# A change to a kernel

A Trainium2 kernel in Tile for eight cores. Each change is traced through the code before it is run; then its result is given, and at the end why.

## The inputs

From the reference program:

~~~python
kernel_name = 'mk_seq_postln_d1_jaxref_r8_8682ca'
_drawn_inputs = setup_float32
def setup_float32(seed: int=0):
    np.random.seed(seed)
    _w = jnp.asarray
    def _L0_attn_setup():
        import jax, jax.numpy as jnp
        import numpy as np
        import math
        B, T, E = (1, 256, 128)
        H = 16
        D = E // H
        L = 64
        key = jax.random.key(0)
        ks = jax.random.split(key, 7)
        s = lambda fan: 1.0 / math.sqrt(fan)
        return {'hidden_states': jax.random.normal(ks[0], (B, T, E), dtype=jnp.float32), 'Wq': jax.random.normal(ks[1], (E, E), dtype=jnp.float32) * s(E), 'Wk_down': jax.random.normal(ks[2], (L, E), dtype=jnp.float32) * s(E), 'Wv_down': jax.random.normal(ks[3], (L, E), dtype=jnp.float32) * s(E), 'q_to_latent': jax.random.normal(ks[4], (H, D, L), dtype=jnp.float32) * s(D), 'v_up': jax.random.normal(ks[5], (H, L, D), dtype=jnp.float32) * s(L), 'Wout': jax.random.normal(ks[6], (E, E), dtype=jnp.float32) * s(E)}
    _L0_attn_in = _L0_attn_setup()
    def _L0_ffn_setup():
        import jax, jax.numpy as jnp
        import numpy as np
        B, S, D = (4, 256, 128)
        E, H, TOP_K = (8, 256, 2)
        key = jax.random.key(0)
        k_x, k_g, k_w1, k_w2, k_w3 = jax.random.split(key, 5)
        s_d = 1.0 / np.sqrt(D)
        s_h = 1.0 / np.sqrt(H)
        return {'x': jax.random.normal(k_x, (B, S, D), dtype=jnp.float32), 'w_gate': jax.random.normal(k_g, (D, E), dtype=jnp.float32) * s_d, 'w1': jax.random.normal(k_w1, (E, D, H), dtype=jnp.float32) * s_d, 'w3': jax.random.normal(k_w3, (E, D, H), dtype=jnp.float32) * s_d, 'w2': jax.random.normal(k_w2, (E, H, D), dtype=jnp.float32) * s_h}
    _L0_ffn_in = _L0_ffn_setup()
    _d = {'L0_attn_hidden_states': _L0_attn_in['hidden_states'], 'L0_attn_Wq': _L0_attn_in['Wq'], 'L0_attn_Wk_down': _L0_attn_in['Wk_down'], 'L0_attn_Wv_down': _L0_attn_in['Wv_down'], 'L0_attn_q_to_latent': _L0_attn_in['q_to_latent'], 'L0_attn_v_up': _L0_attn_in['v_up'], 'L0_attn_Wout': _L0_attn_in['Wout'], 'L0_ffn_w_gate': _L0_ffn_in['w_gate'], 'L0_ffn_w1': _L0_ffn_in['w1'], 'L0_ffn_w3': _L0_ffn_in['w3'], 'L0_ffn_w2': _L0_ffn_in['w2']}
    _x0 = _d['L0_attn_hidden_states']
    _d['L0_attn_hidden_states'] = jax.random.normal(jax.random.fold_in(jax.random.key(0), 1), (16, 512, 128), dtype=_x0.dtype)
    del _x0
    return _d
def setup_float32(seed=0):
    import zlib
    import numpy as np
    out = dict(_drawn_inputs(seed))
    spreads = {}
    factors = {}
    for name, (base, spread) in spreads.items():
        noise = np.random.default_rng([zlib.crc32(name.encode()), seed]).standard_normal(out[name].shape)
        drawn = base * np.exp(spread * noise) if base else spread * noise
        out[name] = jnp.asarray(drawn.astype(out[name].dtype))
    for name, factor in factors.items():
        out[name] = (out[name] * factor).astype(out[name].dtype)
    return out
def setup_inputs():
    return {k: jnp.asarray(v).astype(jnp.bfloat16) for k, v in setup_float32(0).items()}
~~~

## The kernel

This version passes the check below.

~~~python
import concourse.bass as bass
import concourse.tile as tile
from concourse import mybir
BF = mybir.dt.bfloat16
F32 = mybir.dt.float32
ACT = mybir.ActivationFunctionType
ALU = mybir.AluOpType
GROUPS = [list(range(8))]
NB = 2
T = 512
H = 16
NE = 8
def input_shard_spec():
    return {"L0_attn_hidden_states": (("core_a", "core_b", "hbm"), None, None)}
def kernel(tc, ins, outs):
    nc = tc.nc
    hs = ins["L0_attn_hidden_states"]
    out = outs[0]
    with (
        tc.sbuf_pool(name="const", bufs=1) as cp,
        tc.sbuf_pool(name="work", bufs=3) as wp,
        tc.psum_pool(name="acc", bufs=1) as ap,
    ):
        warm = cp.tile([128, 512], BF, name="warm")
        nc.vector.memset(warm[:], 0.0)
        wact = cp.tile([128, 1], F32, name="wact")
        nc.scalar.activation(wact[:], warm[:, 0:1], ACT.Exp)
        identb = cp.tile([128, 128], BF, name="identb")
        nc.gpsimd.memset(identb[:], 1.0)
        nc.gpsimd.affine_select(identb[:], identb[:], pattern=[[-1, 128]], compare_op=ALU.is_equal, fill=0.0, base=0, channel_multiplier=1)
        q2l = cp.tile([128, 64], BF, name="q2l")
        nc.sync.dma_start(out=q2l[:], in_=ins["L0_attn_q_to_latent"].rearrange("h d l -> (h d) l"))
        x = [cp.tile([128, 4, 128], BF, name=f"x{b}") for b in range(NB)]
        nc.sync.dma_start(out=x[0][:].rearrange("p (f j) e -> p f j e", f=2), in_=hs[0].rearrange("(f p j) e -> p f j e", f=2, j=2))
        wkd = cp.tile([64, 128], BF, name="wkd")
        nc.sync.dma_start(out=wkd[:], in_=ins["L0_attn_Wk_down"][:, :])
        wq = cp.tile([128, 128], BF, name="wq")
        nc.sync.dma_start(out=wq[:], in_=ins["L0_attn_Wq"][:, :])
        wvd = cp.tile([64, 128], BF, name="wvd")
        nc.sync.dma_start(out=wvd[:], in_=ins["L0_attn_Wv_down"][:, :])
        vup = cp.tile([64, 16, 8], BF, name="vup")
        nc.sync.dma_start(out=vup[:], in_=ins["L0_attn_v_up"].rearrange("h l d -> l h d"))
        nc.sync.dma_start(out=x[1][:].rearrange("p (f j) e -> p f j e", f=2), in_=hs[1].rearrange("(f p j) e -> p f j e", f=2, j=2))
        wout = cp.tile([128, 128], BF, name="wout")
        nc.sync.dma_start(out=wout[:], in_=ins["L0_attn_Wout"][:, :])
        wgb = cp.tile([128, 8], BF, name="wgb")
        nc.sync.dma_start(out=wgb[:], in_=ins["L0_ffn_w_gate"][:, :])
        w1 = cp.tile([128, NE, 256], BF, name="w1")
        nc.sync.dma_start(out=w1[:], in_=ins["L0_ffn_w1"].rearrange("e d h -> d e h"))
        w3 = cp.tile([128, NE, 256], BF, name="w3")
        nc.sync.dma_start(out=w3[:], in_=ins["L0_ffn_w3"].rearrange("e d h -> d e h"))
        w2 = cp.tile([128, NE, 2, 128], BF, name="w2")
        nc.sync.dma_start(out=w2[:], in_=ins["L0_ffn_w2"].rearrange("e (c p) d -> p e c d", p=128))
        hm = cp.tile([128, 16], F32, name="hm")
        nc.gpsimd.memset(hm[:], 1.0)
        nc.gpsimd.affine_select(hm[:], hm[:], pattern=[[-8, 16]], compare_op=ALU.is_ge, fill=0.0, base=0, channel_multiplier=1)
        nc.gpsimd.affine_select(hm[:], hm[:], pattern=[[8, 16]], compare_op=ALU.is_ge, fill=0.0, base=7, channel_multiplier=-1)
        tri = cp.tile([128, 64], BF, name="tri")
        nc.gpsimd.memset(tri[:], 1.0)
        for o in (0, 64):
            nc.gpsimd.affine_select(tri[o : o + 64, :], tri[o : o + 64, :], pattern=[[1, 64]], compare_op=ALU.is_ge, fill=0.0, base=0, channel_multiplier=-1)
        vd = [cp.tile([128, 8, 8, 18], BF, name=f"vd{b}") for b in range(NB)]
        pz = [cp.tile([128, 2, 2, 2, 64], BF, name=f"pz{i}") for i in range(6)]
        xd = [cp.tile([128, 8, 2, 64], BF, name=f"xd{b}") for b in range(NB)]
        def fill_v(b):
            nc.gpsimd.memset(vd[b][:], 0.0)
            nc.gpsimd.memset(vd[b][0:64, :, :, 8:9], 1.0)
            nc.gpsimd.memset(vd[b][64:128, :, :, 17:18], 1.0)
        for t in pz:
            nc.gpsimd.memset(t[:, :, :, 0, :], 0.0)
        fill_v(0)
        km = [cp.tile([128, 8, 8, 2, 64], BF, name=f"km{b}") for b in range(NB)]
        wvT = cp.tile([128, 128], BF, name="wvT")
        wkT = cp.tile([128, 128], BF, name="wkT")
        wqT = cp.tile([128, 128], BF, name="wqT")
        woutT = cp.tile([128, 128], BF, name="woutT")
        wg = cp.tile([128, 8], F32, name="wg")
        q2lT = cp.tile([64, 128], BF, name="q2lT")
        xT = [cp.tile([128, T], BF, name=f"xT{b}") for b in range(NB)]
        qT = [cp.tile([128, T], BF, name=f"qT{b}") for b in range(NB)]
        kT = [cp.tile([128, T], BF, name=f"kT{b}") for b in range(NB)]
        pvt = [cp.tile([128, 4, 128], BF, name=f"pvt{b}") for b in range(NB)]
        x1 = [cp.tile([128, 4, 128], F32, name=f"x1{b}") for b in range(NB)]
        x1T = [cp.tile([128, T], BF, name=f"x1T{b}") for b in range(NB)]
        xg = [cp.tile([128, NE, T], BF, name=f"xg{b}") for b in range(NB)]
        gTs = [[cp.tile([128, 256], BF, name=f"gT{b}{f}") for f in range(2)] for b in range(NB)]
        sel = cp.tile([128, 4, 128], BF, name="sel")
        neghalf = cp.tile([128, 2], F32, name="neghalf")
        identf = cp.tile([128, 128], F32, name="identf")
        iota8 = cp.tile([128, 8], F32, name="iota8")
        pools = {}
        def bank(tag="misc"):
            return ap.tile([128, 512], F32, name=tag)
        def big():
            return pools["big"].tile([128, 1024], F32, name="big")
        def tpose(dst, src, copy, ps):
            r, c = src.shape[0], src.shape[1]
            psb = ps[:].bitcast(BF)
            nc.tensor.transpose(psb[0:c, 0:r], src, identb[0:r, 0:r])
            copy(dst, psb[0:c, 0:r])
        def transpose_x(b, ps):
            psb = ps[:].bitcast(BF)
            for n in range(4):
                nc.tensor.transpose(psb[:, n * 128 : (n + 1) * 128], x[b][:, n, :], identb[:])
            return xT[b][:].rearrange("c (f p j) -> c f p j", f=2, j=2), psb[:, 0:512].rearrange("c (f j p) -> c f p j", f=2, j=2)
        def dup_x(b):
            nc.gpsimd.tensor_copy(xd[b][:], xT[b][:].rearrange("p (m s) -> p m s", m=8).unsqueeze(2).to_broadcast([128, 8, 2, 64]))
        def v_mm(b, half, tag):
            ps = bank(tag)
            for m in range(4):
                nc.tensor.matmul(ps[:, m * 128 : (m + 1) * 128], lhsT=xd[b][:, half * 4 + m, :, :].rearrange("p a s -> p (a s)"), rhs=wvT[:], start=True, stop=True)
            return ps[:].rearrange("p (m q a d) -> p m q a d", m=4, q=8, a=2)
        def v_evac(b, half, src):
            m = slice(half * 4, half * 4 + 4)
            nc.vector.tensor_copy(vd[b][0:64, m, :, 0:8], src[0:64, :, :, 0, :])
            nc.vector.tensor_copy(vd[b][64:128, m, :, 9:17], src[64:128, :, :, 1, :])
        def mask_k(b, q):
            for k in range(2):
                nc.vector.tensor_scalar(km[b][:, q, :, k, :], kT[b][:].rearrange("p (m s) -> p m s", m=8), hm[:, 2 * q + k : 2 * q + k + 1], None, op0=ALU.mult)
        def score(dst, b, q, m, t0, t1):
            nc.tensor.matmul(dst, lhsT=km[b][:, q, m, :, :].rearrange("p k s -> p (k s)"), rhs=qT[b][:, t0:t1], start=True, stop=True)
        def mask(dst, src):
            shape = list(src.shape)
            m = tri[:].unsqueeze(1)
            if len(shape) == 4:
                m = m.unsqueeze(1)
            nc.vector.tensor_tensor(dst, src, m.to_broadcast(shape), op=ALU.mult)
        slot = [0]
        normed = set()
        pvq = []
        late = []
        zn = [0]
        class Part:
            def __init__(self, b, f):
                self.b, self.f, self.acc = b, f, None
            def mm(self, n, q, m, l):
                first = self.acc is None
                if first:
                    self.acc = bank("pv")
                o = self.acc[:, n * 144 + q * 18 : n * 144 + q * 18 + 18]
                nc.tensor.matmul(o, lhsT=l, rhs=vd[self.b][:, m, q, :], start=first, stop=True, skip_group_check=True)
            def normalise(self):
                rs = wp.tile([128, 2, 16], F32, name="rs")
                a4 = self.acc[:, 0:288].rearrange("p (n h d) -> p n h d", n=2, h=16)
                nc.vector.reciprocal(rs[:], a4[:, :, :, 8])
                for n in range(2):
                    nc.vector.tensor_tensor(
                        pvt[self.b][:, 2 * self.f + n, :].rearrange("p (h d) -> p h d", h=16),
                        a4[:, n, :, 0:8],
                        rs[:, n, :].unsqueeze(2).to_broadcast([128, 16, 8]),
                        op=ALU.mult,
                    )
                normed.add((self.b, self.f))
            def zz(self):
                zn[0] += 1
                return pz[zn[0] % 6]
            def pairs01(self, q):
                b, t = self.b, big()
                for i in range(2):
                    score(t[:, i * 256 : i * 256 + 256], b, q + i, 0, 0, 256)
                for i in range(2):
                    o = 512 + i * 256
                    score(t[:, o : o + 192], b, q + i, 1, 64, 256)
                    score(t[:, o + 192 : o + 256], b, q + i, 3, 192, 256)
                a, z = self.expo(t), self.zz()
                def masks():
                    d = a[:, 0:512].rearrange("p (i c s) -> p i c s", i=2, s=64)[:, :, 0, :]
                    mask(d, d)
                    mask(z[:, :, :, 1, :], a[:, 512:1024].rearrange("p (i c s) -> p i c s", i=2, s=64)[:, :, 0:4:3, :])
                l = []
                for i in range(2):
                    o = 512 + i * 256
                    l.append((0, q + i, 0, a[:, i * 256 : i * 256 + 128]))
                    l.append((1, q + i, 0, a[:, i * 256 + 128 : i * 256 + 256]))
                    l.append((0, q + i, 1, self.flat(z, i, 0)))
                    l.append((1, q + i, 1, a[:, o + 64 : o + 192]))
                    l.append((1, q + i, 3, self.flat(z, i, 1)))
                self.after(masks, l)
            def rest0(self):
                self.rest(2, 1, 128)
            def rest1(self):
                self.rest(6, 1, 384)
            def rest(self, m, n, t0):
                b, t = self.b, big()
                for q in range(8):
                    score(t[:, q * 128 : q * 128 + 128], b, q, m, t0, t0 + 128)
                a = self.expo(t)
                def masks():
                    d = a[:].rearrange("p (q c s) -> p q c s", q=8, s=64)[:, :, 0, :]
                    mask(d, d)
                self.after(masks, [(n, q, m, a[:, q * 128 : q * 128 + 128]) for q in range(8)])
            def below1(self, q):
                b, t = self.b, big()
                for m in range(4):
                    score(t[:, m * 256 : m * 256 + 256], b, q, m, 256, 512)
                a = self.expo(t)
                self.after(lambda: None, [(n, q, m, a[:, m * 256 + n * 128 : m * 256 + n * 128 + 128]) for n in range(2) for m in range(4)])
            def pairs1(self, q):
                b, t = self.b, big()
                for i in range(2):
                    o = i * 512
                    score(t[:, o : o + 256], b, q + i, 4, 256, 512)
                    score(t[:, o + 256 : o + 448], b, q + i, 5, 320, 512)
                    score(t[:, o + 448 : o + 512], b, q + i, 7, 448, 512)
                a, z = self.expo(t), self.zz()
                def masks():
                    v = a[:].rearrange("p (i c s) -> p i c s", i=2, s=64)
                    mask(v[:, :, 0, :], v[:, :, 0, :])
                    mask(z[:, :, :, 1, :], v[:, :, 4:8:3, :])
                l = []
                for i in range(2):
                    o = i * 512
                    l.append((0, q + i, 4, a[:, o : o + 128]))
                    l.append((1, q + i, 4, a[:, o + 128 : o + 256]))
                    l.append((0, q + i, 5, self.flat(z, i, 0)))
                    l.append((1, q + i, 5, a[:, o + 320 : o + 448]))
                    l.append((1, q + i, 7, self.flat(z, i, 1)))
                self.after(masks, l)
            def flat(self, z, i, k):
                return z[:, i, k, :, :].rearrange("p a s -> p (a s)")
            def expo(self, t):
                a = wp.tile([128, 1024], BF, name="a", bufs=10)
                last_exp[0] = nc.scalar.activation(a[:], t[:], ACT.Exp, scale=0.125)
                return a
            def after(self, masks, l):
                late.append(masks)
                ready = max(slot[0] + 4, 6)
                for x in l:
                    pvq.append((ready, "mm", lambda x=x: self.mm(*x)))
                end_slot()
            def last(self):
                ready = pvq[-1][0]
                pvq.append((ready, "norm", self.normalise))
                pvq.append((ready, "gap", lambda: None))
        def run_pv(k):
            n = 0
            while pvq and n < k and pvq[0][0] <= slot[0]:
                _, kind, f = pvq[0]
                if kind != "mm" and n:
                    return
                pvq.pop(0)
                f()
                n = n + 1 if kind == "mm" else k
        def run_late(keep):
            while len(late) > keep:
                late.pop(0)()
        free = []
        last_exp = [None]
        order = mybir.DependencyInfo(mybir.DependencyClass.NoSync, mybir.DependencyReason.DATA)
        active = []
        waiting = []
        finished = set()
        def step():
            if waiting and waiting[0][0] in normed and all(free or (slot[0] - f) % 2 == 1 or slot[0] - f >= 13 for f, _, _ in active):
                key, g = waiting.pop(0)
                active.append((slot[0], key, g))
            for t in list(active):
                if next(t[2], "end") == "end":
                    active.remove(t)
                    finished.add(t[1])
        def end_slot():
            step()
            run_pv(12)
            f = todo.pop(slot[0], None)
            if f is not None:
                f()
            run_late(3)
            slot[0] += 1
        todo = {}
        def layernorm(src):
            st = wp.tile([128, 2, 6], F32, name="st")
            mv = wp.tile([128, 2, 2], F32, name="mv")
            rstd = wp.tile([128, 2], F32, name="rstd")
            for i in range(2):
                nc.vector.bn_stats(st[:, i, :], src[:, i, :])
            for i in range(2):
                nc.vector.bn_aggr(mv[:, i, :], st[:, i, :])
            nc.gpsimd.tensor_scalar(rstd[:], mv[:, :, 1], 1e-5, None, op0=ALU.add)
            nc.gpsimd.tensor_tensor(rstd[:], rstd[:], neghalf[:], op=ALU.pow)
            def scale(dst, eng):
                for i in range(2):
                    eng.tensor_scalar(dst[:, i, :], src[:, i, :], mv[:, i, 0:1], rstd[:, i : i + 1], op0=ALU.subtract, op1=ALU.mult)
            return scale
        def post(b, f):
            s2 = slice(2 * f, 2 * f + 2)
            s256 = slice(256 * f, 256 * f + 256)
            psb = bank()[:].bitcast(BF)
            hT = wp.tile([128, 256], BF, name="hT")
            for n in range(2):
                nc.tensor.transpose(psb[:, n * 128 : (n + 1) * 128], pvt[b][:, 2 * f + n, :], identb[:])
            yield
            (nc.scalar.copy if free else nc.vector.tensor_copy)(hT[:], psb[:, 0:256])
            if not free:
                yield
            ps = bank()
            hTj = hT[:].rearrange("c (p j) -> c j p", j=2)
            for j in range(2):
                nc.tensor.matmul(ps[:, j * 128 : (j + 1) * 128], lhsT=hTj[:, j, :], rhs=woutT[:], start=True, stop=True)
            yield
            r = wp.tile([128, 2, 128], F32, name="r")
            nc.vector.tensor_tensor(r[:].rearrange("p n d -> p (n d)"), x[b][:, s2, :].rearrange("p n d -> p (n d)"), ps[:, 0:256], op=ALU.add)
            scale = layernorm(r)
            yield
            yield
            scale(x1[b][:, s2, :], nc.vector)
            yield
            ps = bank()
            for n in range(2):
                nc.tensor.transpose(ps[:, n * 128 : (n + 1) * 128], x1[b][:, 2 * f + n, :], identf[:])
            yield
            x1Tf = wp.tile([128, 256], F32, name="x1Tf")
            nc.vector.tensor_copy(x1Tf[:], ps[:, 0:256])
            (nc.scalar.copy if free else nc.vector.tensor_copy)(x1T[b][:, s256], ps[:, 0:256])
            if not free:
                yield
            ps = bank()
            for n in range(2):
                nc.tensor.matmul(ps[:, n * 8 : (n + 1) * 8], lhsT=x1Tf[:, n * 128 : (n + 1) * 128], rhs=wg[:], start=True, stop=True)
            yield
            lg = wp.tile([128, 2, 8], F32, name="lg")
            nc.vector.tensor_copy(lg[:].rearrange("p n e -> p (n e)"), ps[:, 0:16])
            top = wp.tile([128, 2, 8], F32, name="top")
            ix = wp.tile([128, 2, 8], mybir.dt.uint16, name="ix")
            th = wp.tile([128, 2, 2], F32, name="th2")
            m1 = wp.tile([128, 2, 8], F32, name="m1")
            m2 = wp.tile([128, 2, 8], F32, name="m2")
            g = wp.tile([128, 2, 8], BF, name="g")
            ixf = wp.tile([128, 2, 2], F32, name="ixf")
            for n in range(2):
                nc.vector.max(top[:, n, :], lg[:, n, :])
            nc.vector.tensor_tensor(th[:, :, 0:1], top[:, :, 0:1], top[:, :, 1:2], op=ALU.subtract)
            nc.scalar.activation(th[:, :, 0:1], th[:, :, 0:1], ACT.Tanh, scale=0.5)
            for n in range(2):
                nc.vector.max_index(ix[:, n, :], top[:, n, :], lg[:, n, :])
            nc.vector.tensor_copy(ixf[:], ix[:, :, 0:2])
            nc.vector.tensor_tensor(m1[:], iota8[:].unsqueeze(1).to_broadcast([128, 2, 8]), ixf[:, :, 0:1].to_broadcast([128, 2, 8]), op=ALU.is_equal)
            nc.vector.tensor_tensor(m2[:], iota8[:].unsqueeze(1).to_broadcast([128, 2, 8]), ixf[:, :, 1:2].to_broadcast([128, 2, 8]), op=ALU.is_equal)
            yield
            yield
            nc.vector.tensor_scalar(th[:, :, 1:2], th[:, :, 0:1], -0.5, 0.5, op0=ALU.mult, op1=ALU.add)
            nc.vector.tensor_scalar(th[:, :, 0:1], th[:, :, 0:1], 0.5, 0.5, op0=ALU.mult, op1=ALU.add)
            nc.vector.tensor_tensor(m2[:], m2[:], th[:, :, 1:2].to_broadcast([128, 2, 8]), op=ALU.mult)
            nc.vector.tensor_tensor(m1[:], m1[:], th[:, :, 0:1].to_broadcast([128, 2, 8]), op=ALU.mult)
            nc.vector.tensor_tensor(g[:], m1[:], m2[:], op=ALU.add)
            if not free:
                yield
            psb = bank()[:].bitcast(BF)
            for n in range(2):
                nc.tensor.transpose(psb[0:8, n * 128 : (n + 1) * 128], g[:, n, :], identb[:])
            yield
            gT = gTs[b][f]
            nc.vector.tensor_copy(gT[0:8, :], psb[0:8, 0:256])
            gd = tc.dram_tile([8, 256], BF, name=f"gd{b}{f}")
            nc.sync.dma_start(out=gd[:], in_=gT[0:8, :])
            gb = cp.tile([128, NE, 256], BF, name=f"gb{b}{f}")
            nc.sync.dma_start(out=gb[:], in_=gd[:].partition_broadcast(128))
            if (b, f) == (1, 1):
                for e in range(0, 4, 2):
                    ps = pools["unit"].tile([128, 512], F32, name="unit")
                    for i in range(2):
                        nc.tensor.matmul(ps[:, i * 256 : i * 256 + 256], lhsT=sel[:, e + i, :], rhs=gT[:], start=True, stop=True)
                    nc.vector.tensor_tensor(xg[b][:, e : e + 2, s256], ps[:].rearrange("p (e t) -> p e t", e=2), x1T[b][:, s256].unsqueeze(1).to_broadcast([128, 2, 256]), op=ALU.mult)
                    yield
            else:
                for _ in range(6):
                    yield
            for e in range(4 if (b, f) == (1, 1) else 0, NE, 4):
                eng = nc.gpsimd if (b, f) == (1, 0) or (b, f, e) == (0, 0, 4) else nc.vector
                eng.tensor_tensor(xg[b][:, e : e + 4, s256], gb[:, e : e + 4, :], x1T[b][:, s256].unsqueeze(1).to_broadcast([128, 4, 256]), op=ALU.mult)
                yield
        def up(w, b, f, e, src):
            t = pools["unit"].tile([128, 512], F32, name="unit")
            s = slice(256 * f, 256 * f + 256)
            rhs = src[b][:, s] if w is w1 else src[b][:, e, s]
            for c in range(2):
                nc.tensor.matmul(t[:, c * 256 : (c + 1) * 256], lhsT=w[:, e, c * 128 : (c + 1) * 128], rhs=rhs, start=True, stop=True)
            return t
        def down(y, e, hx):
            for j in range(2):
                for c in range(2):
                    nc.tensor.matmul(y[:, j * 128 : (j + 1) * 128], lhsT=hx[:, c * 256 + j * 128 : c * 256 + j * 128 + 128], rhs=w2[:, e, c, :], start=(e == 0 and c == 0 and j == 0), stop=(e == NE - 1 and c == 1), skip_group_check=True)
        def finish(b, f, y, eng):
            mine = cp.tile([128, 2, 128], BF, name=f"mine{b}{f}")
            every = cp.tile([128, 8, 256], BF, name=f"every{b}{f}")
            r = wp.tile([128, 2, 128], F32, name="r")
            nc.vector.tensor_tensor(r[:].rearrange("p n d -> p (n d)"), x1[b][:, 2 * f : 2 * f + 2, :].rearrange("p n d -> p (n d)"), y[:, 0:256], op=ALU.add)
            scale = layernorm(r)
            yield
            scale(mine, eng)
            with tc.collective(replica_groups=GROUPS, shared_outs=[every[:]], sems=1) as cc:
                (recv,) = cc.sems
                cc.remote_dma_broadcast_einops(every[:], mine[:].rearrange("p n d -> p (n d)"), remote_sem=recv, repeat="R p f -> S p R f")
                cc.wait_inc(recv, 16, acquire=[every[:]])
            nc.sync.dma_start(out=out.rearrange("(r b) (f p j) d -> b f p r (j d)", b=2, f=2, j=2)[b, f], in_=every[:])
        def first():
            fill = bank("pv")
            def keep_warm(n):
                for _ in range(n):
                    nc.tensor.matmul(fill[:, 0:256], lhsT=warm[:, 0:128], rhs=warm[:, 0:256], start=True, stop=True)
            keep_warm(8)
            tpose(q2lT[:], q2l[:], nc.vector.tensor_copy, big())
            keep_warm(3)
            ps = big()
            nc.tensor.matmul(ps[:, 0:128], lhsT=wkd[:], rhs=q2lT[:], start=True, stop=True)
            nc.vector.tensor_copy(wkT[:], ps[:, 0:128])
            dst, src = transpose_x(0, big())
            nc.vector.tensor_copy(dst[:, 0, :, :], src[:, 0, :, :])
            nc.scalar.copy(dst[:, 1, :, :], src[:, 1, :, :])
            dup_x(0)
            tpose(wqT[:], wq[:], nc.scalar.copy, big())
            keep_warm(4)
            ps = big()
            nc.tensor.matmul(ps[:, 0:512], lhsT=wkT[:], rhs=xT[0][:], start=True, stop=True)
            nc.scalar.copy(kT[0][:], ps[:, 0:512])
            ps = big()
            nc.tensor.matmul(ps[:, 0:512], lhsT=wqT[:], rhs=xT[0][:], start=True, stop=True)
            nc.vector.tensor_copy(qT[0][:], ps[:, 0:512])
            for q in range(3):
                mask_k(0, q)
            keep_warm(9)
            for q in range(8):
                nc.gpsimd.memset(km[1][:, q, :, :, :], 0.0)
            def side0():
                ps = bank()
                nc.tensor.matmul(ps[:, 0:128], lhsT=wvd[:], rhs=vup[:].rearrange("l h d -> l (h d)"), start=True, stop=True)
                yield
                nc.vector.tensor_copy(wvT[:], ps[:, 0:128])
                yield
                va, vb = v_mm(0, 0, "misc"), v_mm(0, 1, "pv")
                yield
                v_evac(0, 0, va)
                yield
                v_evac(0, 1, vb)
                fill_v(1)
                dst, src = transpose_x(1, bank())
                yield
                for f in range(2):
                    nc.vector.tensor_copy(dst[:, f, :, :], src[:, f, :, :])
                dup_x(1)
                yield
                ps = bank()
                nc.tensor.matmul(ps[:], lhsT=wkT[:], rhs=xT[1][:], start=True, stop=True)
                yield
                nc.vector.tensor_copy(kT[1][:], ps[:])
                for h in range(H):
                    s8 = slice(8 * h, 8 * h + 8)
                    nc.sync.dma_start(out=km[1][s8, h // 2, :, h % 2, :], in_=kT[1][s8, :].rearrange("p (m s) -> p m s", m=8))
                yield
                ps = bank()
                nc.tensor.matmul(ps[:], lhsT=wqT[:], rhs=xT[1][:], start=True, stop=True)
                yield
                nc.vector.tensor_copy(qT[1][:], ps[:])
                yield
                va = v_mm(1, 0, "misc")
                yield
                v_evac(1, 0, va)
                yield
                va = v_mm(1, 1, "misc")
                yield
                v_evac(1, 1, va)
                yield
                tpose(woutT[:], wout[:], nc.vector.tensor_copy, bank())
                nc.vector.tensor_copy(wg[:], wgb[:])
                nc.gpsimd.memset(neghalf[:], -0.5)
                nc.gpsimd.tensor_copy(identf[:], identb[:])
                nc.gpsimd.memset(gTs[1][1][:], 0.0)
                nc.gpsimd.memset(sel[:], 1.0)
                nc.gpsimd.affine_select(sel[:], sel[:], pattern=[[-1, 4], [0, 128]], compare_op=ALU.is_equal, fill=0.0, base=0, channel_multiplier=1)
                nc.gpsimd.iota(iota8[:], pattern=[[1, 8]], base=0, channel_multiplier=0, allow_small_or_imprecise_dtypes=True)
            normed.add("go")
            waiting.append(("go", side0()))
            for b, f in ((0, 1), (0, 0), (1, 0), (1, 1)):
                waiting.append(((b, f), post(b, f)))
            for k, q in ((0, 3), (2, 4), (4, 5), (6, 6), (7, 7)):
                todo[k] = lambda q=q: mask_k(0, q)
        def attention0():
            p = Part(0, 1)
            for q in range(0, 8, 2):
                p.below1(q)
                p.below1(q + 1)
                p.pairs1(q)
            p.rest1()
            p.last()
        def attention1():
            p = Part(0, 0)
            for q in range(0, 8, 2):
                p.pairs01(q)
            p.rest0()
            p.last()
            p = Part(1, 0)
            for q in range(0, 8, 2):
                p.pairs01(q)
            p.rest0()
            p.last()
            p = Part(1, 1)
            p.rest1()
            for q in range(0, 8, 2):
                if q == 6:
                    p.pairs1(q)
                p.below1(q)
                p.below1(q + 1)
                if q != 6:
                    p.pairs1(q)
            p.last()
        def second():
            pend = []
            ys = {}
            def run_down(keep):
                while len(pend) > keep:
                    b, f, e, hx = pend.pop(0)
                    if e == 0:
                        ys[b, f] = bank("pv")
                    down(ys[b, f], e, hx)
                    if e == NE - 1:
                        last = (b, f) == (1, 1)
                        active.append((-100, ("out", b, f), finish(b, f, ys[b, f], nc.vector if last else nc.gpsimd)))
            def half_slot():
                slot[0] += 1
                run_late(0)
                run_pv(100)
                step()
            def multiply(b, f, e, u):
                while (b, f) not in finished:
                    half_slot()
                t3 = up(w3, b, f, e, xg)
                hx = wp.tile([128, 512], BF, name="hx", bufs=6)
                if e % 2 == 1:
                    h3 = wp.tile([128, 512], BF, name="h3", bufs=4)
                    nc.scalar.copy(h3[:], t3[:])
                    nc.vector.tensor_tensor(hx[:], u[:], h3[:], op=ALU.mult)
                else:
                    nc.vector.tensor_tensor(hx[:], u[:], t3[:], op=ALU.mult)
                pend.append((b, f, e, hx))
                run_down(2)
            prev = None
            for b, f in ((0, 1), (0, 0), (1, 0), (1, 1)):
                for e in range(NE):
                    t1 = up(w1, b, f, e, x1T)
                    u = wp.tile([128, 512], BF, name="u", bufs=6)
                    tc.add_manual_dep(nc.scalar.activation(u[:], t1[:], ACT.Silu).ins, last_exp[0].ins.name, order, reason="order")
                    half_slot()
                    if prev is not None:
                        multiply(*prev)
                    prev = (b, f, e, u)
            multiply(*prev)
            run_down(0)
            while active:
                half_slot()
        E = mybir.EngineType
        with tc.psum_pool(name="big", bufs=3) as pools["big"]:
            with tc.manual_schedule(engines={E.PE, E.DVE, E.Activation}):
                first()
                attention0()
            with tc.manual_schedule(engines={E.PE, E.DVE, E.Activation}):
                attention1()
        with tc.psum_pool(name="unit", bufs=6, reuse_waits="tile") as pools["unit"]:
            with tc.manual_schedule(engines={E.Activation, E.Pool}):
                free.append(1)
                second()
~~~

## The check

Each version is built for the chip and then run in the instruction-level simulator with its race detector on. The run must end, and the outputs must be finite and agree with the reference within bounds. A version can fail by a data race, a semaphore race, a deadlock, NaN or inf, wrong values, a read of memory that it has not written, or a refusal by the build. The simulator fills memory that was never written with NaN and refuses most reads of bytes that still belong to an earlier tile. Tile gives a tile its slot at its first write; tiles of one tag take their slots in the order in which the code first writes them, while other ready work may be reordered; a deadlock over slots is found when the kernel is built.

## Change 1, to the kernel above

~~~diff
--- before.py
+++ after.py
@@ -131,8 +131,12 @@
         late = []
         zn = [0]
         class Part:
-            def __init__(self, b, f):
+            def __init__(self, b, f, held=False):
                 self.b, self.f, self.acc = b, f, None
+                self.held = [] if held else None
+            def release(self):
+                pvq.extend(self.held)
+                self.held = None
             def mm(self, n, q, m, l):
                 first = self.acc is None
                 if first:
@@ -219,14 +223,14 @@
             def flat(self, z, i, k):
                 return z[:, i, k, :, :].rearrange("p a s -> p (a s)")
             def expo(self, t):
-                a = wp.tile([128, 1024], BF, name="a", bufs=10)
+                a = wp.tile([128, 1024], BF, name="a", bufs=14)
                 last_exp[0] = nc.scalar.activation(a[:], t[:], ACT.Exp, scale=0.125)
                 return a
             def after(self, masks, l):
                 late.append(masks)
                 ready = max(slot[0] + 4, 6)
                 for x in l:
-                    pvq.append((ready, "mm", lambda x=x: self.mm(*x)))
+                    (pvq if self.held is None else self.held).append((ready, "mm", lambda x=x: self.mm(*x)))
                 end_slot()
             def last(self):
                 ready = pvq[-1][0]
@@ -254,7 +258,7 @@
             if waiting and waiting[0][0] in normed and all(free or (slot[0] - f) % 2 == 1 or slot[0] - f >= 13 for f, _, _ in active):
                 key, g = waiting.pop(0)
                 active.append((slot[0], key, g))
-            for t in list(active):
+            for t in sorted(active, key=lambda t: -((slot[0] - t[0]) % 2)):
                 if next(t[2], "end") == "end":
                     active.remove(t)
                     finished.add(t[1])
@@ -365,7 +369,7 @@
                 for _ in range(6):
                     yield
             for e in range(4 if (b, f) == (1, 1) else 0, NE, 4):
-                eng = nc.gpsimd if (b, f) == (1, 0) or (b, f, e) == (0, 0, 4) else nc.vector
+                eng = nc.gpsimd if (b, f) == (1, 0) or (b, f, e) == (0, 1, 4) else nc.vector
                 eng.tensor_tensor(xg[b][:, e : e + 4, s256], gb[:, e : e + 4, :], x1T[b][:, s256].unsqueeze(1).to_broadcast([128, 4, 256]), op=ALU.mult)
                 yield
         def up(w, b, f, e, src):
@@ -415,7 +419,7 @@
             ps = big()
             nc.tensor.matmul(ps[:, 0:512], lhsT=wqT[:], rhs=xT[0][:], start=True, stop=True)
             nc.vector.tensor_copy(qT[0][:], ps[:, 0:512])
-            for q in range(3):
+            for q in range(2):
                 mask_k(0, q)
             keep_warm(9)
             for q in range(8):
@@ -469,24 +473,27 @@
                 nc.gpsimd.iota(iota8[:], pattern=[[1, 8]], base=0, channel_multiplier=0, allow_small_or_imprecise_dtypes=True)
             normed.add("go")
             waiting.append(("go", side0()))
-            for b, f in ((0, 1), (0, 0), (1, 0), (1, 1)):
+            for b, f in ((0, 0), (0, 1), (1, 0), (1, 1)):
                 waiting.append(((b, f), post(b, f)))
-            for k, q in ((0, 3), (2, 4), (4, 5), (6, 6), (7, 7)):
-                todo[k] = lambda q=q: mask_k(0, q)
+            for k, l in ((0, (2, 3)), (1, (4,)), (2, (5,)), (3, (6,)), (4, (7,))):
+                todo[k] = lambda l=l: [mask_k(0, q) for q in l]
         def attention0():
-            p = Part(0, 1)
-            for q in range(0, 8, 2):
-                p.below1(q)
-                p.below1(q + 1)
-                p.pairs1(q)
-            p.rest1()
-            p.last()
-        def attention1():
-            p = Part(0, 0)
+            p, p1 = Part(0, 0), Part(0, 1, held=True)
             for q in range(0, 8, 2):
                 p.pairs01(q)
+                if q < 6:
+                    p1.below1(q // 2)
             p.rest0()
             p.last()
+            p1.release()
+            p1.pairs1(0)
+            for q in range(3, 8):
+                p1.below1(q)
+                if q % 2 == 1:
+                    p1.pairs1(q - 1)
+            p1.rest1()
+            p1.last()
+        def attention1():
             p = Part(1, 0)
             for q in range(0, 8, 2):
                 p.pairs01(q)
@@ -533,7 +540,7 @@
                 pend.append((b, f, e, hx))
                 run_down(2)
             prev = None
-            for b, f in ((0, 1), (0, 0), (1, 0), (1, 1)):
+            for b, f in ((0, 0), (0, 1), (1, 0), (1, 1)):
                 for e in range(NE):
                     t1 = up(w1, b, f, e, x1T)
                     u = wp.tile([128, 512], BF, name="u", bufs=6)
~~~

### Trace

1. Hunks in order.
 - `Part.__init__`/`release`: a part may hold its PV entries in a private list.
 - `a`: tag `a` goes from 10 to 14 buffers of 2048 bytes.
 - `after`: routes entries to `pvq` or to `held`.
 - `step`: `active` is run sorted, odd age first.
 - `xg`: the gpsimd half moves from (0,0,4) to (0,1,4).
 - `first`: masks q=0,1 in advance; the `todo` table changes; posts run (0,0) before (0,1).
 - `attention0`: interleaves parts (0,0) and (0,1); `attention1` drops (0,0).
 - `second`: the loop starts with (0,0).

2. Space. Tag `a` grows by 8 KiB. Const tiles come to about 135 KB (km 32768, xg, gb and every 16384 each). Work tiles are about 54 KB including 28672 for `a`. The sum is near 190 KB against about 208 KiB usable, so it fits. PSUM stays at misc 1, pv 1, big 3×2: eight banks.

3. Slots of `attention0`. pairs01(0) is slot 0, below1(0) 1, pairs01(2) 2, below1(1) 3, pairs01(4) 4, below1(2) 5, pairs01(6) 6, rest0 7. Then pairs1(0) 8, below1(3) 9, pairs1(2) 10, below1(4) 11, below1(5) 12, pairs1(4) 13, below1(6) 14, below1(7) 15, pairs1(6) 16, rest1 17. Every q of `below1` occurs once, and `pairs1` gets 0, 2, 4, 6. Coverage is complete.

4. Are the km blocks masked before their scores? Slot 0 needs q=0,1, done in `first`. `todo[0]` gives 2 and 3 at the end of slot 0, before slot 2. `todo[1]`, `todo[2]` give 4 and 5 before slot 4. `todo[3]`, `todo[4]` give 6 and 7 before slot 6. Rest0 at slot 7 has all eight. `l=l` binds each list.

5. PV order. `ready = max(slot[0] + 4, 6)`. Slot 6 pops 12, slot 7 pops 8, slot 8 pops 10, slot 10 pops 10, slot 11 pops rest0's 8 and returns at the norm. Norm runs at slot 12, gap at 13. At `p.last()` the last `pvq` element is rest0's, ready 11, since p1's entries are still in `held`. The held 24 start at slot 14, so both parts never have the single `pv` bank at once: p1's `bank("pv")` is first written after `normalise` of (0,0). Its first matmul carries start, and later column groups find cleared bits and overwrite, as the Trainium skill's PSUM page describes for one first_mm per bank. The 112 entries go 12 a slot from 14 to 22, with 4 at slot 23; norm 24, gap 25.

6. Can tag `a` deadlock, with PE, DVE and ACT in code order? Tiles are finished thus: slot 0 at 6, 2 at 7, 4 at 8, 6 at 10, 7 at 11, 1 at 14, 3 and 5 at 15, 8 at 16, 9 at 17, 10 and 11 at 18. Live including the new one: 7 at slot 9, 9 at slot 13, 10 at slots 14 and 15, 9 at slot 17. The peak is 10, under 14. Part (1,0) then drains from slot 26, with about 9 live.

7. Is a `pz` tile overwritten before its reader? Mask of slot j is traced at the end of j+3, its PV not before j+4. Index 1 serves slots 0 and 13: read at 6, rewritten at 16. Index 2: read at 7, rewritten at 19. Index 5 (slot 8): read at 16, rewritten at 23 by slot 20. Index 0 (slot 10): read by 18, rewritten at 24. Index 1 again (slot 13): read by 20, rewritten at 29. Always read first.

8. The misc bank during attention. `side0` starts at 0; at slot 13 it has age 13 and evacuates, and post (0,0) then starts and writes (norm was traced at 12). At slot 14 the sort runs the post's `hT` read first, then `tpose(woutT...)`, `neghalf`, `identf`, `iota8`. The post uses woutT at 15, neghalf at 16, identf at 19: all written before. Post (0,1): at slot 25 (0,0) has age 12, refused; it starts at 26, where (0,0) reads first at age 13. Post (1,0): normed at slot 30, starts at 31 with (0,1) at age 5. Even ages write and odd ages read, so each read precedes the next write. Post (0,0) ends at slot 34.

9. Transition to `second`. Slot is 36; half slot h has value 36+h, and free removes some yields. Post (0,1) stopped after age 9, (1,0) after age 4. At h2 (1,0) goes first and writes misc with x1 transposes (A), then (0,1) writes g transposes (B). At h3 (0,1) reads B, then (1,0) reads A with DVE and `nc.scalar.copy`, then writes C. So B's write is traced before A's read. Is that a cycle? Here `manual_schedule` names only Activation and Pool, so DVE may take A's ready read ahead of B's. On ACT, A's copy at h3 precedes the tanh at h4 that needs C; the tanh B's gates need was issued at slot 35. A is released, B written, B read, C written: no cycle.

10. Later misc tiles. D (pvt of (1,1)) at h4 after C's read; E at h5 after ACT's hT copy; F (g of (1,0)) at h6 before E's read in the same step, which depends on E alone. G at h9, H at h10, I at h13 each follow their predecessor's read. No ACT or Pool instruction waits on a later one of its own queue.

11. The `pv` bank in `second`. (0,0) is finished already, so `multiply` does not stall: e=0 at h2, e=1 at h3, e=2 at h4, when `run_down(2)` first takes `bank("pv")`. PV of (1,1): 48 left by slot 35's end are not all gone until h3; its norm runs in h4's `half_slot`, before that `multiply`. The order is tight but holds.

12. Reads of x1T and xg. x1T for (0,1) was written at slot 33, for (1,0) at h3 (used near h18), for (1,1) at h10. The xg loop waits on `finished`: (0,1) ends at h11, costing one extra half slot; (1,0) at h15, (1,1) at h17. finish (0,0) reads y at h13, before the next group's first down.

13. The moved xg multiply on gpsimd reads only SBUF (gb, x1T), so it is legal; (0,0)'s both halves go to DVE at slots 32 and 33, after gb's DMA issued at 26. The collectives run (0,0), (0,1), (1,0), (1,1), alike on every core, each with its own `mine`, `every` and out slice.

14. Weighing. No fault followed from the steps. The riskiest place is misc tile B written in the trace before A's read at h2/h3; it is closed by `tc.manual_schedule(engines={E.Activation, E.Pool})`, which leaves PE and DVE free to reorder. Next is the held PV list against the one `pv` bank, closed by `p1.release()` after `p.last()`. The forecast is a pass, with a slot deadlock as the remaining doubt.

Verdict before the run: it passes the check (chance of passing: 86 in 100).

### Result

The version passed the check.

## Why change 1 passed

A near version deadlocked:

~~~text
concourse.bass_interp.DeadlockException: Deadlock detected!
Tile misc_525 (needed by I-526, InstMatmult from kernel.py::99) is waiting for a slot of tag 'misc' (without tag= or offset=, a tile's tag is its name) of pool 'acc' (bufs=1); all of that tag's slots are held by misc_512.
If the tiles on a line above must be live at the same time, raise bufs= for their tag or give some of them another tag.
Core 0, ins I-527, InstTensorCopy from kernel.py::100 deadlocked waiting for instruction I-526, InstMatmult from kernel.py::99 to complete in instruction I-527
[cut]
~~~

From that version to this one:

~~~diff
--- before.py
+++ after.py
@@ -259,5 +259,5 @@
                 key, g = waiting.pop(0)
                 active.append((slot[0], key, g))
-            for t in list(active):
+            for t in sorted(active, key=lambda t: -((slot[0] - t[0]) % 2)):
                 if next(t[2], "end") == "end":
                     active.remove(t)
~~~

The tightest place is the single `misc` bank while PE, DVE and Activation are manually scheduled in `attention0`. Part (0,0) is normalised at slot 12, so `post` (0,0) writes `misc` at slot 13, when `side0` has age 13. At slot 14 `side0` runs its last step, which begins with `tpose(woutT[:], wout[:], nc.vector.tensor_copy, bank())`, and `post` copies `hT` out of `misc` on DVE.

`sorted(active, key=lambda t: -((slot[0] - t[0]) % 2))` runs the odd age first: `post` (age 1) reads before `side0` (age 14) takes the bank.

The near version's `list(active)` keeps starting order, so `side0` goes first. Its transpose (I-526) needs misc_525 while misc_512, in code order the bank of the `pvt` transposes of `post`, holds the only slot. I-527, the `tpose` copy on DVE, waits for I-526, and the read that would free misc_512 is queued behind I-527. The rule comes from the message (one slot, bufs=1) and the code's manual order.

The same sort also acts at slot 32, where it puts the read of `post` (1,0) at age 1 ahead of the write of `post` (0,1) at age 6; with `list(active)` that place is not run. Held PV entries also keep the two parts from holding the single `pv` bank at once.

On a chip. No chip run of this version is shown, and a pass in the simulator leaves that open.

The trace in hindsight. The forecast was right. Step 8 decided it: at slot 14 "the sort runs the post's `hT` read first".

Step 11 is false in "48 left by slot 35's end": part (1,1) has 112 entries and 48 were popped in slots 32 to 35, so 64 were left. Its end is unchanged, since the last entries are ready at 39, which is h3, and the norm runs at h4.

Step 14 weighs the places poorly in "The riskiest place is misc tile B": the near version deadlocked at the `tpose(woutT...)` bank of slot 14, which step 8 had closed.

Steps 6 and 9 rest on an assumption about what `manual_schedule` fixes; the deadlock message agrees with code order inside `attention0`, and the pass settles the doubt over tiles A and B in the checker.

To carry over. When interleaved generators share a one-buffer PSUM tag under a manually scheduled engine order, list per slot who writes and who reads that tag, and check that each read is emitted before the next tile's first write, or at least neither depends on that write nor is queued behind work that does, including the call order inside one step.
